# Two token-conditioned layers: ternary weights, then NF4 weights with LoRA

A Trainium2 kernel in raw Bass, and a series of changes to it. Each change is traced through the code, then its result is given.

The kernel walks 16 tiles of 128 rows through two layers, with one instruction stream per engine and explicit semaphores between them. The tensor engine transposes each input tile, multiplies it with the layer's weights and then with a per-token mixing matrix, while the scalar and vector engines split fp32 operands into a rounded part and a remainder. Layer 0 uses ternary weights `T0` with a column scale from the mean absolute weight. During layer 0 the engines also build the layer 1 weights, from NF4 codes expressed as maxima of lines plus a LoRA product of `loraA` and `loraB`. The gpsimd engine adds biases, forms remainders and scales the NF4 levels, and the sync engine issues most of the loads and all the stores.

## The inputs

The reference program's inputs, by name, type and shape:

~~~text
x: float32 [32, 64, 1024]
itok_B_0_15: int32 [32]
L0_cond_weights: float32 [16, 64, 64]
L0_ffn_w: float32 [1024, 1024]
L0_ffn_b: float32 [1024]
L1_cond_weights: float32 [16, 64, 64]
L1_ffn_q_weight: int32 [1024, 1024]
L1_ffn_q_scale: float32 [16384]
L1_ffn_bias: float32 [1024]
L1_ffn_lora_A: float32 [8, 1024]
L1_ffn_lora_B: float32 [1024, 8]
~~~

## The kernel

This version passes the check below.

~~~python
from contextlib import ExitStack
import numpy as np
import concourse.bass as bass
from concourse import mybir
F32 = mybir.dt.float32
F32R = mybir.dt.float32r
I32 = mybir.dt.int32
I8 = mybir.dt.int8
ALU = mybir.AluOpType
ACT = mybir.ActivationFunctionType
P = 128
BANK = 512
THRESHOLD = 0.05
LORA_SCALING = 32.0 / 8.0
NF4_LEVELS = [-1.0, -0.6961928009986877, -0.5250730514526367, -0.39491748809814453,
              -0.28444138169288635, -0.18477343022823334, -0.09105003625154495, 0.0,
              0.07958029955625534, 0.16093020141124725, 0.24611230194568634, 0.33791524171829224,
              0.44070982933044434, 0.5626170039176941, 0.7229568362236023, 1.0]
NF4_ZERO = 7
def line_through(a, level_a, b, level_b):
    f = np.float32
    want = (f(level_a), f(level_b))
    def near(v):
        up = down = f(v)
        yield up
        for _ in range(200):
            up, down = np.nextafter(up, f(9)), np.nextafter(down, f(-9))
            yield up
            yield down
    for slope in near((float(level_b) - float(level_a)) / (b - a)):
        for offset in near(float(level_a) - a * float(slope)):
            if all(f(q * float(slope) + float(offset)) == w for q, w in zip((a, b), want)):
                return float(slope), float(offset)
    raise ValueError("no such line")
def nf4_lines():
    lv = [np.float32(x) for x in NF4_LEVELS]
    z = NF4_ZERO
    above = [line_through(k, lv[z + k], k + 1, lv[z + k + 1]) for k in (1, 3, 5, 7)]
    below = [line_through(-k, -lv[z - k], -k - 1, -lv[z - k - 1]) for k in (1, 3, 5)]
    below.append((-0.5, 1.0 - 0.5 * z))
    for q in range(16):
        d = q - z
        up = max(0.0, *(np.float32(d * s + o) for s, o in above))
        down = max(0.0, *(np.float32(d * s + o) for s, o in below))
        assert np.float32(up) - np.float32(down) == lv[q]
    return above, below
def build(nc, x, itok, mix0, w0, b0, mix1, q_weight, q_scale, b1, lora_a, lora_b, out):
    B, C, T = x.shape
    NCOND = mix0.shape[0]
    G = q_scale.shape[0] * 64 // T // T * (T // 64)
    R = lora_a.shape[0]
    NT = B * C // P
    KB = T // P
    NH = T // BANK
    HB = KB // NH
    ND = KB * NH
    GH = G // NH
    NL = 4
    NC = NL - 1
    LR = 2
    assert C * 2 == P and NH == 2 and ND == NT and G == 16 and R == 8
    above, below = nf4_lines()
    x_v = x.rearrange("(t s) c f -> t (s c) f", s=2)
    out_v = out.rearrange("(t s) c f -> t (s c) f", s=2)
    w0_v = w0.rearrange("(k p) o -> k p o", p=P)
    q_v = q_weight.rearrange("(o p) (h i) -> o h p i", p=P, h=NH)
    scale_v = q_scale.rearrange("(o p g) -> p o g", p=P, g=G)
    lora_b_v = lora_b.rearrange("(o p) r -> p o r", p=P)
    with ExitStack() as ctx:
        def sb(name, shape, dt):
            return ctx.enter_context(nc.sbuf_tensor(name, shape, dt))
        def ps(name, shape):
            return ctx.enter_context(nc.psum_tensor(name, shape, F32))
        def sem(name):
            return ctx.enter_context(nc.semaphore(name))
        X = sb("X", [P, NT, T], F32)
        xin = sb("xin", [P, 2, T], F32)
        T0 = sb("T0", [P, KB, T], F32R)
        Wh = sb("Wh", [P, KB, T], F32R)
        Wl = sb("Wl", [P, KB, T], F32R)
        hh = sb("hh", [P, 2, KB, P], F32R)
        hl = sb("hl", [P, 2, KB, P], F32R)
        ys = sb("ys", [P, BANK], F32)
        yh = sb("yh", [P, NH, BANK], F32R)
        yl = sb("yl", [P, NH, BANK], F32R)
        col_scale = sb("col_scale", [P, T], F32)
        bias = sb("bias", [P, T], F32)
        mix_raw = sb("mix_raw", [P, P], F32)
        mix_h = sb("mix_h", [P, 2, P], F32R)
        mix_l = sb("mix_l", [P, 2, P], F32R)
        loraA = sb("loraA", [P, T], F32R)
        loraB = sb("loraB", [P, T], F32R)
        scales = sb("scales", [P, KB, G], F32)
        ident = sb("ident", [P, P], F32)
        q_raw = sb("q_raw", [P, BANK], I32)
        q_mid = sb("q_mid", [P, 2, BANK], I8)
        side_p = sb("side_p", [P, 2, BANK], F32)
        side_n = sb("side_n", [P, BANK], F32)
        tok = sb("tok", [1, B], I32)
        def w_raw(k):
            return X[:, NT - KB + k, :]
        ones = X[:, 7, 0:P]
        a_raw = X[:, 6, :]
        b_wide = X[:, 5, :].rearrange("p (o r) -> p o r", o=KB)
        b_raw = X[:, 4, 0:KB * R].rearrange("p (o r) -> p o r", o=KB)
        xT = [ps(f"xT{h}", [P, HB, P]) for h in range(NH)]
        acc = [ps(f"acc{n}", [P, BANK]) for n in range(NH)]
        z = ps("z", [P, BANK])
        wT = ps("wT", [P, HB, P])
        line = [ps(f"line{j}", [P, BANK]) for j in range(LR)]
        wT_flat = wT[:, :, :].rearrange("p b c -> p (b c)")
        xT_flat = xT[1][:, :, :].rearrange("p b c -> p (b c)")
        col_sum = [wT_flat, xT_flat]
        s_tok = sem("s_tok")
        s_xin = [sem(f"s_xin{k}") for k in range(2)]
        s_win = [sem(f"s_win{k}") for k in range(KB)]
        s_mixin = sem("s_mixin")
        s_b0 = sem("s_b0")
        s_b1 = sem("s_b1")
        s_scales = sem("s_scales")
        s_ain = sem("s_ain")
        s_bin = sem("s_bin")
        s_qin = sem("s_qin")
        s_out = sem("s_out")
        s_zero = sem("s_zero")
        s_ident = sem("s_ident")
        s_fill = sem("s_fill")
        s_settled = sem("s_settled")
        s_xb = sem("s_xb")
        s_xT = sem("s_xT")
        s_hh = sem("s_hh")
        s_hl = sem("s_hl")
        s_acc = sem("s_acc")
        s_ys = sem("s_ys")
        s_yh = sem("s_yh")
        s_ylt0 = sem("s_ylt0")
        s_yl0 = sem("s_yl0")
        s_yl1 = sem("s_yl1")
        s_mixh = sem("s_mixh")
        s_mixl = sem("s_mixl")
        s_z = sem("s_z")
        s_zs = sem("s_zs")
        s_res = sem("s_res")
        s_neg = sem("s_neg")
        s_T0 = sem("s_T0")
        s_sign = sem("s_sign")
        s_abs = sem("s_abs")
        s_abs2 = sem("s_abs2")
        s_sum = sem("s_sum")
        s_colsum = sem("s_colsum")
        s_colscale = sem("s_colscale")
        s_ah = sem("s_ah")
        s_al = sem("s_al")
        s_b4 = sem("s_b4")
        s_bT = sem("s_bT")
        s_loraB = sem("s_loraB")
        s_qmid = sem("s_qmid")
        s_line = sem("s_line")
        s_max = sem("s_max")
        s_lev = sem("s_lev")
        s_wn = sem("s_wn")
        s_wT = sem("s_wT")
        s_Wh = sem("s_Wh")
        s_Wl = sem("s_Wl")
        LAST = 2 * NT - 1
        abs_order = [k ^ 1 for k in range(KB)]
        def need(eng, s, v):
            if not isinstance(v, int) or v > 0:
                eng.wait_ge(s, v)
        def tile_of(g, layer):
            return X[:, bass.ds(g - layer * NT, 1), :].rearrange("p a f -> p (a f)")
        def half_of(g, layer, n):
            return tile_of(g, layer)[:, n * BANK:(n + 1) * BANK]
        def exists(g):
            return not isinstance(g, int) or 0 <= g <= LAST
        def layer_of(g, layer):
            return g // NT if isinstance(g, int) else layer
        def has_piece(d, layer):
            return 0 <= d < ND if isinstance(d, int) else layer == 0
        def steps(eng, one, loop, start=None):
            for layer in range(2):
                first = layer * NT
                if start and layer == 0:
                    start()
                else:
                    one(first, 0, layer)
                    one(first + 1, 1, layer)
                with eng.Fori(first // 2 + 1, (first + NT) // 2 - 1) as i:
                    loop["i"] = i
                    for parity in range(2):
                        one(2 * i + parity, parity, layer)
                one(first + NT - 2, 0, layer)
                one(first + NT - 1, 1, layer)
        def half_index(g, off, parity, loop):
            if isinstance(g, int):
                return (g + off) // 2
            return loop["i"] + (parity + off) // 2
        block = ctx.enter_context(nc.Block())
        @block.sync
        def _(sp):
            loop = {}
            def load_x(g, parity, layer):
                need(sp, s_xT, NH * (g - 1))
                need(sp, s_xb, g - 1)
                if layer == 0:
                    src = x_v[bass.ds(g, 1)].rearrange("a p f -> p (a f)")
                else:
                    sp.wait_ge(s_res, NH * (g - NT + 1))
                    src = tile_of(g, layer)
                sp.dma_start(xin[:, parity, :], src).then_inc(s_xin[parity], 16)
            def load_mix(g, layer):
                need(sp, s_mixl, g)
                table = mix1 if layer else mix0
                for s in range(2):
                    c = sp.value_load(tok[0:1, bass.ds(2 * (g - layer * NT) + s, 1)],
                                      min_val=0, max_val=NCOND - 1)
                    sp.dma_start(mix_raw[s * C:(s + 1) * C, s * C:(s + 1) * C],
                                 table[bass.ds(c, 1)].rearrange("a c d -> c (a d)")
                                 ).then_inc(s_mixin, 16)
            def load_q(d, o, parity):
                need(sp, s_qmid, d)
                sp.dma_start(q_raw[:, :], q_v[bass.ds(o, 1), parity].rearrange("a p i -> p (a i)")
                             ).then_inc(s_qin, 16)
            def store(g):
                sp.wait_ge(s_res, NH * (g + 1))
                sp.dma_start(out_v[bass.ds(g - NT, 1)].rearrange("a p f -> p (a f)"),
                             tile_of(g, 1)).then_inc(s_out, 16)
            load_x(0, 0, 0)
            for k in range(KB):
                sp.dma_start(w_raw(k), w0_v[k]).then_inc(s_win[k], 16)
                if k == 1:
                    sp.dma_start(tok[:, :], itok.rearrange("(a b) -> a b", a=1)).then_inc(s_tok, 16)
            load_x(1, 1, 0)
            load_q(0, 0, 0)
            sp.wait_ge(s_tok, 16)
            sp.wait_ge(s_fill, 4)
            load_mix(0, 0)
            for r in range(4):
                sp.dma_start(a_raw[32 * r:32 * r + R, :], lora_a).then_inc(s_ain, 16)
            sp.dma_start(scales[:, :, :], scale_v).then_inc(s_scales, 16)
            def one(g, parity, layer):
                if exists(g + 2):
                    load_x(g + 2, parity, layer_of(g + 2, layer))
                if layer == 0 and isinstance(g, int) and g == NT - 2:
                    sp.wait_ge(s_xb, NT)
                    sp.dma_start(bias[:, :], b1.rearrange("(a f) -> a f", a=1).to_broadcast([P, T])
                                 ).then_inc(s_b1, 16)
                if exists(g + 1):
                    load_mix(g + 1, layer_of(g + 1, layer))
                if layer == 0 and not (isinstance(g, int) and g + 1 >= ND):
                    load_q(g + 1, half_index(g, 1, parity, loop), 1 - parity)
                if layer == 1 and not (isinstance(g, int) and g - 2 < NT):
                    store(g - 2)
            steps(sp, one, loop)
            store(LAST - 1)
            store(LAST)
            sp.wait_ge(s_out, 16 * NT)
        @block.gpsimd
        def _(pool):
            loop = {}
            def settle():
                pool.sem_inc(s_settled, 1)
            def add_bias(g, parity, layer):
                pool.wait_ge(s_xin[parity], 16 * ((g // 2 if isinstance(g, int) else loop["gi"])
                                                  + 1))
                if isinstance(g, int) and g == 0:
                    pool.wait_ge(s_b0, 16)
                if isinstance(g, int) and g == NT:
                    pool.wait_ge(s_b1, 16)
                settle()
                pool.tensor_tensor(tile_of(g, layer), xin[:, parity, :], bias[:, :], ALU.add
                                   ).then_inc(s_xb, 1)
            def low_y(g, n):
                pool.wait_ge(s_yh, NH * g + n + 1)
                settle()
                pool.tensor_tensor(yl[:, n, :], ys[:, :], yh[:, n, :].bitcast(F32), ALU.subtract
                                   ).then_inc(s_yl0, 1)
            def weight(d, parity, o):
                lev = side_p[:, parity, :]
                pool.wait_ge(s_max, 2 * NC * (d + 1))
                settle()
                pool.tensor_tensor(lev, lev, side_n[:, :], ALU.subtract).then_inc(s_lev, 1)
                pool.wait_ge(s_lev, d + 1)
                settle()
                sc = scales[:, bass.ds(o, 1), parity * GH:(parity + 1) * GH].rearrange(
                    "p a g -> p (a g)").unsqueeze(2).to_broadcast([P, GH, BANK // GH])
                lev3 = lev.rearrange("p (g i) -> p g i", g=GH)
                pool.tensor_tensor(lev3, lev3, sc, ALU.mult).then_inc(s_wn, 1)
            pool.memset(ident[:, :], 0.0).then_inc(s_zero, 1)
            pool.wait_ge(s_zero, 1)
            pool.affine_select(out=ident[:, :], in_=ident[:, :], compare_op=ALU.not_equal, fill=1.0,
                               base=0, pattern=[[-1, P]], channel_multiplier=1).then_inc(s_ident, 1)
            add_bias(0, 0, 0)
            for j in range(1, KB - 1):
                pool.wait_ge(s_abs, j + 1)
                if j == KB - 2:
                    pool.wait_ge(s_abs2, 1)
                if j == 1:
                    pool.tensor_tensor(col_scale[:, :], w_raw(abs_order[0]), w_raw(abs_order[1]),
                                       ALU.add).then_inc(s_sum, 1)
                else:
                    pool.wait_ge(s_sum, j - 1)
                    pool.tensor_tensor(col_scale[:, :], col_scale[:, :], w_raw(abs_order[j]),
                                       ALU.add).then_inc(s_sum, 1)
            pool.wait_ge(s_scales, 16)
            def one(g, parity, layer):
                if exists(g + 1):
                    loop["gi"] = half_index(g, 1, parity, loop)
                    add_bias(g + 1, 1 - parity, layer_of(g + 1, layer))
                if layer == 0:
                    if not (isinstance(g, int) and g == 0):
                        low_y(g, 0)
                    weight(g, parity, half_index(g, 0, parity, loop))
                    if not (isinstance(g, int) and g == 0):
                        low_y(g, 1)
            steps(pool, one, loop)
        @block.scalar
        def _(act):
            loop = {}
            def high_x(g, parity):
                for h in range(NH):
                    act.wait_ge(s_xT, NH * g + h + 1)
                    if h == 0:
                        need(act, s_acc, NH * (g - 1))
                    act.activation(hh[:, parity, h * HB:(h + 1) * HB, :], xT[h][:, :, :], ACT.Copy
                                   ).then_inc(s_hh, 1)
            def high_mix(g, parity):
                act.wait_ge(s_mixin, 32 * (g + 1))
                need(act, s_z, NH * (g - 1))
                act.activation(mix_h[:, parity, :], mix_raw[:, :], ACT.Copy).then_inc(s_mixh, 1)
            def high_y(g, n, layer):
                m = NH * g + n
                need(act, s_z, m - 1)
                if layer == 0 and not (isinstance(g, int) and g == 0):
                    act.wait_ge(s_ys, m - NH + 1)
                    src = ys[:, :]
                else:
                    act.wait_ge(s_acc, m + 1)
                    src = acc[n][:, :]
                act.activation(yh[:, n, :], src, ACT.Copy).then_inc(s_yh, 1)
            def lines(d, parity, start, stop):
                if start == 0:
                    act.wait_ge(s_qin, 16 * (d + 1))
                    need(act, s_line, 2 * NL * (d - 1))
                    act.activation(q_mid[:, parity, :], q_raw[:, :], ACT.Copy,
                                   bias=-float(NF4_ZERO)).then_inc(s_qmid, 1)
                    act.wait_ge(s_qmid, d + 1)
                for number in range(start, stop):
                    side, j = divmod(number, NL)
                    slope, offset = (above, below)[side][j]
                    if j == 0 and side == 0:
                        need(act, s_wT, d - 1)
                        dst = side_p[:, parity, :]
                    elif j == 0:
                        need(act, s_lev, d)
                        dst = side_n[:, :]
                    else:
                        c = NC * side + j - 1
                        need(act, s_max, 2 * NC * d + c - LR + 1)
                        if isinstance(d, int) and d == 0:
                            act.wait_ge(s_loraB, NH)
                        dst = line[c % LR][:, :]
                    act.activation(dst, q_mid[:, parity, :], ACT.Copy, scale=slope, bias=offset
                                   ).then_inc(s_line, 1)
            def high_w(d, parity, o):
                act.wait_ge(s_wT, d + 1)
                act.activation(Wh[:, parity * HB:(parity + 1) * HB, bass.ds(o * P, P)], wT[:, :, :],
                               ACT.Copy).then_inc(s_Wh, 1)
            act.dma_start(b_raw, lora_b_v).then_inc(s_bin, 16)
            act.dma_start(bias[:, :], b0.rearrange("(a f) -> a f", a=1).to_broadcast([P, T])
                          ).then_inc(s_b0, 16)
            high_x(0, 0)
            for k in abs_order:
                if k % 2:
                    act.wait_ge(s_win[k], 16)
                    act.activation(T0[:, k, :], w_raw(k), ACT.Sign).then_inc(s_sign, 1)
                    act.wait_ge(s_sign, k // 2 + 1)
                else:
                    act.wait_ge(s_T0, k + 1)
                act.activation(w_raw(k), w_raw(k), ACT.Abs).then_inc(s_abs, 1)
                if k == KB - 1:
                    high_x(1, 1)
            def start():
                for n in range(NH):
                    high_y(0, n, 0)
                high_x(2, 0)
                high_mix(0, 0)
                for h in range(NH):
                    act.wait_ge(s_bT, h + 1)
                    act.activation(loraB[:, h * BANK:(h + 1) * BANK], line[h][:, :], ACT.Copy
                                   ).then_inc(s_loraB, 1)
                lines(0, 0, 0, 6)
                for n in range(NH):
                    act.wait_ge(s_colsum, n + 1)
                    act.activation(col_scale[:, n * BANK:(n + 1) * BANK], col_sum[n], ACT.Copy,
                                   scale=1.0 / T).then_inc(s_colscale, 1)
                lines(0, 0, 6, 8)
                act.wait_ge(s_ain, 64)
                act.activation(loraA[:, :], a_raw, ACT.Copy).then_inc(s_ah, 1)
                high_mix(1, 1)
                lines(1, 1, 0, 1)
                high_y(1, 0, 0)
                lines(1, 1, 1, 6)
                high_w(0, 0, 0)
                lines(1, 1, 6, 8)
                high_y(1, 1, 0)
            def one(g, parity, layer):
                if exists(g + 1):
                    high_x(g + 1, 1 - parity)
                high_mix(g, parity)
                if layer == 0:
                    lines(g, parity, 0, 4)
                high_y(g, 0, layer)
                if layer == 0:
                    lines(g, parity, 4, 6)
                if has_piece(g - 1, layer):
                    high_w(g - 1, 1 - parity, half_index(g, -1, parity, loop))
                if layer == 0:
                    lines(g, parity, 6, 8)
                high_y(g, 1, layer)
            steps(act, one, loop, start)
        @block.vector
        def _(dve):
            loop = {}
            def low_mix(g, parity):
                dve.wait_ge(s_mixh, g + 1)
                dve.tensor_tensor(mix_l[:, parity, :], mix_raw[:, :],
                                  mix_h[:, parity, :].bitcast(F32), ALU.subtract
                                  ).then_inc(s_mixl, 1)
            def low_x(g, parity):
                for h in range(NH):
                    dve.wait_ge(s_hh, NH * g + h + 1)
                    blocks = slice(h * HB, (h + 1) * HB)
                    dve.tensor_tensor(hl[:, parity, blocks, :], xT[h][:, :, :],
                                      hh[:, parity, blocks, :].bitcast(F32), ALU.subtract
                                      ).then_inc(s_hl, 1)
            def leave_y(g, n, layer):
                m = NH * g + n
                if isinstance(g, int) and g == 0:
                    dve.wait_ge(s_yh, n + 1)
                    dve.tensor_tensor(yl[:, n, :], acc[n][:, :], yh[:, n, :].bitcast(F32),
                                      ALU.subtract).then_inc(s_ylt0, 1)
                elif layer == 0:
                    dve.wait_ge(s_acc, m + 1)
                    need(dve, s_yl0, m - NH)
                    if isinstance(g, int) and g == 1:
                        dve.wait_ge(s_colscale, n + 1)
                    dve.tensor_tensor(ys[:, :], acc[n][:, :],
                                      col_scale[:, n * BANK:(n + 1) * BANK], ALU.mult
                                      ).then_inc(s_ys, 1)
                else:
                    dve.wait_ge(s_yh, m + 1)
                    dve.tensor_tensor(yl[:, n, :], acc[n][:, :], yh[:, n, :].bitcast(F32),
                                      ALU.subtract).then_inc(s_yl1, 1)
            def result(g, n, layer):
                dve.wait_ge(s_z, NH * g + n + 1)
                dve.wait_ge(s_xb, g + 1)
                t = half_of(g, layer, n)
                dve.tensor_tensor(t, t, z[:, :], ALU.add).then_inc(s_res, 1)
            def scale_z(n):
                dve.wait_ge(s_z, n + 1)
                dve.wait_ge(s_colscale, n + 1)
                dve.tensor_tensor(z[:, :], z[:, :], col_scale[:, n * BANK:(n + 1) * BANK],
                                  ALU.mult).then_inc(s_zs, 1)
                dve.wait_ge(s_zs, n + 1)
            def maxima(d, parity, start, stop):
                for c in range(start, stop):
                    side, j = divmod(c, NC)
                    dst = side_n[:, :] if side else side_p[:, parity, :]
                    dve.wait_ge(s_line, 2 * NL * d + NL * side + j + 2)
                    if j == 0:
                        ins = dve.scalar_tensor_tensor(dst, dst, 0.0, line[c % LR][:, :],
                                                       ALU.max, ALU.max)
                    else:
                        dve.wait_ge(s_max, 2 * NC * d + c)
                        ins = dve.tensor_tensor(dst, dst, line[c % LR][:, :], ALU.max)
                    ins.then_inc(s_max, 1)
            def low_w(d, parity, o):
                dve.wait_ge(s_Wh, d + 1)
                part = (slice(None), slice(parity * HB, (parity + 1) * HB), bass.ds(o * P, P))
                dve.tensor_tensor(Wl[part], wT[:, :, :], Wh[part].bitcast(F32), ALU.subtract
                                  ).then_inc(s_Wl, 1)
            for where, value in ((X[:, 5, :], 0.0), (mix_raw[:, :], 0.0), (ones, 1.0),
                                 (a_raw, 0.0)):
                dve.memset(where, value).then_inc(s_fill, 1)
            dve.wait_ge(s_bin, 16)
            dve.wait_ge(s_fill, 1)
            dve.tensor_scalar(b_raw, b_raw, LORA_SCALING, None, ALU.mult).then_inc(s_b4, 1)
            dve.wait_ge(s_b4, 1)
            for c in (0, 64):
                dve.tensor_copy(b_wide[:, :, c:c + R].bitcast(F32R), b_raw).then_inc(s_b4, 1)
            dve.wait_ge(s_b4, 3)
            for c in (32, 96):
                dve.tensor_tensor(b_wide[:, :, c:c + R], b_raw, b_wide[:, :, 0:R],
                                  ALU.subtract).then_inc(s_b4, 1)
            for k in range(KB):
                if k % 2:
                    dve.wait_ge(s_abs, k)
                    dve.scalar_tensor_tensor(T0[:, k, :], w_raw(k), THRESHOLD,
                                             T0[:, k, :].bitcast(F32), ALU.is_ge, ALU.mult
                                             ).then_inc(s_T0, 1)
                else:
                    dve.wait_ge(s_win[k], 16)
                    dve.tensor_scalar(T0[:, k, :], w_raw(k), -THRESHOLD, None, ALU.is_le
                                      ).then_inc(s_neg, 1)
                    dve.wait_ge(s_neg, k // 2 + 1)
                    dve.scalar_tensor_tensor(T0[:, k, :], w_raw(k), THRESHOLD,
                                             T0[:, k, :].bitcast(F32), ALU.is_ge, ALU.subtract
                                             ).then_inc(s_T0, 1)
                if k == 0:
                    low_x(0, 0)
            low_x(1, 1)
            def start():
                for n in range(NH):
                    leave_y(0, n, 0)
                dve.wait_ge(s_abs, KB)
                dve.tensor_tensor(w_raw(abs_order[-2]), w_raw(abs_order[-2]),
                                  w_raw(abs_order[-1]), ALU.add).then_inc(s_abs2, 1)
                low_x(2, 0)
                low_mix(0, 0)
                maxima(0, 0, 0, 4)
                leave_y(1, 0, 0)
                scale_z(0)
                maxima(0, 0, 4, 5)
                result(0, 0, 0)
                maxima(0, 0, 5, 6)
                dve.wait_ge(s_ah, 1)
                dve.tensor_tensor(loraA[64:P, :], a_raw[64:P, :], loraA[64:P, :].bitcast(F32),
                                  ALU.subtract).then_inc(s_al, 1)
                low_mix(1, 1)
                maxima(1, 1, 0, 4)
                low_w(0, 0, 0)
                maxima(1, 1, 4, 6)
                leave_y(1, 1, 0)
                scale_z(1)
            def one(g, parity, layer):
                if exists(g - 2):
                    result(g - 2, 1, layer_of(g - 2, layer))
                if exists(g + 1):
                    low_x(g + 1, 1 - parity)
                low_mix(g, parity)
                if layer == 0:
                    maxima(g, parity, 0, 1)
                leave_y(g, 0, layer)
                if layer == 0:
                    maxima(g, parity, 1, 2)
                if exists(g - 1):
                    result(g - 1, 0, layer_of(g - 1, layer))
                if layer == 0:
                    maxima(g, parity, 2, 4)
                if has_piece(g - 1, layer):
                    low_w(g - 1, 1 - parity, half_index(g, -1, parity, loop))
                if layer == 0:
                    maxima(g, parity, 4, 6)
                leave_y(g, 1, layer)
            steps(dve, one, loop, start)
            result(LAST - 1, 1, 1)
            result(LAST, 0, 1)
            result(LAST, 1, 1)
        @block.tensor
        def _(pe):
            loop = {}
            def turn_x(g, parity):
                pe.wait_ge(s_xin[parity], 16 * ((g // 2 if isinstance(g, int) else loop["gi"]) + 1))
                need(pe, s_hl, NH * g)
                for k in range(KB):
                    mm = pe.transpose(xT[k // HB][:, k % HB, :], xin[:, parity, k * P:(k + 1) * P],
                                      ident[:, :])
                    if k % HB == HB - 1:
                        mm.then_inc(s_xT, 1)
            def main(g, n, parity, layer):
                cols = slice(n * BANK, (n + 1) * BANK)
                before = layer_of(g - 1, layer)
                if isinstance(g, int) and g == 1:
                    pe.wait_ge(s_ylt0, n + 1)
                elif before == 0:
                    pe.wait_ge(s_ys, NH * (g - 2) + n + 1)
                else:
                    pe.wait_ge(s_yl1, NH * (g - 1 - NT) + n + 1)
                if n == 0:
                    pe.wait_ge(s_hl, NH * (g + 1))
                if layer == 0:
                    terms = [(hh, T0), (hl, T0)]
                else:
                    terms = [(hh, Wh), (hl, Wh), (hh, Wl)]
                for k in range(KB):
                    if isinstance(g, int) and g == NT and k % HB == 0:
                        pe.wait_ge(s_Wl, ND // NH * (n + 1) - 1 + k // HB)
                    for j, (a, b) in enumerate(terms):
                        mm = pe.matmul(acc[n][:, :], a[:, parity, k, :], b[:, k, cols],
                                       start=(k == 0 and j == 0),
                                       stop=(k == KB - 1 and j == len(terms) - 1))
                mm.then_inc(s_acc, 1)
            def main_first():
                pe.wait_ge(s_hl, NH)
                for k in range(KB):
                    if k == KB - 2:
                        turn_x(1, 1)
                    pe.wait_ge(s_T0, k + 1)
                    for n in range(NH):
                        for a in (hh, hl):
                            mm = pe.matmul(acc[n][:, :], a[:, 0, k, :],
                                           T0[:, k, n * BANK:(n + 1) * BANK],
                                           start=(k == 0 and a is hh),
                                           stop=(k == KB - 1 and a is hl))
                        if k == KB - 1:
                            mm.then_inc(s_acc, 1)
            def mix(g, n, parity, layer):
                m = NH * g + n
                need(pe, s_res, m)
                if isinstance(g, int) and g == 0:
                    pe.wait_ge(s_ylt0, n + 1)
                elif layer == 0:
                    pe.wait_ge(s_yl0, m - NH + 1)
                else:
                    pe.wait_ge(s_yl1, m - NH * NT + 1)
                if n == 0:
                    pe.wait_ge(s_mixl, g + 1)
                pe.matmul(z[:, :], mix_h[:, parity, :], yh[:, n, :], start=True, stop=False)
                pe.matmul(z[:, :], mix_h[:, parity, :], yl[:, n, :], start=False, stop=False)
                pe.matmul(z[:, :], mix_l[:, parity, :], yh[:, n, :], start=False, stop=True
                          ).then_inc(s_z, 1)
            def turn_w(d, parity, o):
                pe.wait_ge(s_wn, d + 1)
                need(pe, s_Wl, d)
                for j in range(HB):
                    k = parity * HB + j
                    pe.matmul(wT[:, j, :], side_p[:, parity, j * P:(j + 1) * P], ident[:, :],
                              is_transpose=True, start=True, stop=False)
                    mm = pe.matmul(wT[:, j, :], loraA[:, k * P:(k + 1) * P],
                                   loraB[:, bass.ds(o * P, P)], start=False, stop=True)
                mm.then_inc(s_wT, 1)
            pe.wait_ge(s_ident, 1)
            turn_x(0, 0)
            pe.wait_ge(s_b4, 5)
            for o in range(KB):
                mm = pe.transpose(line[o // HB][:, o % HB * P:(o % HB + 1) * P], b_wide[:, o, :],
                                  ident[:, :])
                if o % HB == HB - 1:
                    mm.then_inc(s_bT, 1)
            def start():
                main_first()
                turn_x(2, 0)
                main(1, 0, 1, 0)
                pe.wait_ge(s_sum, KB - 2)
                pe.wait_ge(s_fill, 3)
                pe.wait_ge(s_hl, NH * 3)
                for n in range(NH):
                    pe.matmul(col_sum[n], ones, col_scale[:, n * BANK:(n + 1) * BANK],
                              start=True, stop=True).then_inc(s_colsum, 1)
                mix(0, 0, 0, 0)
                main(1, 1, 1, 0)
                mix(0, 1, 0, 0)
                pe.wait_ge(s_colscale, NH)
                pe.wait_ge(s_loraB, NH)
                pe.wait_ge(s_al, 1)
                turn_w(0, 0, 0)
            def one(g, parity, layer):
                if exists(g + 1):
                    loop["gi"] = half_index(g, 1, parity, loop)
                    turn_x(g + 1, 1 - parity)
                main(g, 0, parity, layer)
                if exists(g - 1):
                    mix(g - 1, 0, 1 - parity, layer_of(g - 1, layer))
                if has_piece(g - 1, layer):
                    turn_w(g - 1, 1 - parity, half_index(g, -1, parity, loop))
                main(g, 1, parity, layer)
                if exists(g - 1):
                    mix(g - 1, 1, 1 - parity, layer_of(g - 1, layer))
            steps(pe, one, loop, start)
            mix(LAST, 0, LAST % 2, 1)
            mix(LAST, 1, LAST % 2, 1)
def kernel(**inputs):
    import numpy as _np
    import concourse.bacc as _bacc
    from concourse import mybir as _mybir
    from concourse.bass_utils import run_bass_kernel_spmd as _run
    names = ["x", "itok_B_0_15", "L0_cond_weights", "L0_ffn_w", "L0_ffn_b", "L1_cond_weights",
             "L1_ffn_q_weight", "L1_ffn_q_scale", "L1_ffn_bias", "L1_ffn_lora_A", "L1_ffn_lora_B"]
    nc = _bacc.Bacc("TRN2", target_bir_lowering=False, num_devices=1, dynamic_dma_scratch_size=1024)
    arrays, args = {}, []
    for name in names:
        a = _np.ascontiguousarray(inputs[name])
        arrays[f"in_{name}"] = a
        args.append(nc.dram_tensor(f"in_{name}", a.shape, _mybir.dt.from_np(a.dtype),
                                   kind="ExternalInput").ap())
    shape = arrays["in_x"].shape
    args.append(nc.dram_tensor("out_0", shape, _mybir.dt.float32, kind="ExternalOutput").ap())
    build(nc, *args)
    r = _run(nc, [arrays], core_ids=[0])
    return r.results[0]["out_0"]
~~~

## The check

Each version is built for the chip and then run in the instruction-level simulator with its race detector on. The run must end, and the outputs must be finite and agree with the reference within bounds. A version can fail by a data race (a PSUM bank conflict among them), a semaphore race, a deadlock, NaN or inf, wrong values, a read of memory that it has not written, or a refusal by the build. The simulator fills memory that was never written with NaN and refuses most reads of bytes that still belong to an earlier tile.

## Change 1, to the kernel above

~~~diff
--- before.py
+++ after.py
@@ -307,6 +307,10 @@
                 if exists(g + 1):
                     loop["gi"] = half_index(g, 1, parity, loop)
                     add_bias(g + 1, 1 - parity, layer_of(g + 1, layer))
+                if isinstance(g, int) and g == 0:
+                    pool.wait_ge(s_ah, 1)
+                    pool.tensor_tensor(loraA[64:P, :], a_raw[64:P, :], loraA[64:P, :].bitcast(F32),
+                                       ALU.subtract).then_inc(s_al, 1)
                 if layer == 0:
                     if not (isinstance(g, int) and g == 0):
                         low_y(g, 0)
@@ -389,14 +393,15 @@
                     act.wait_ge(s_bT, h + 1)
                     act.activation(loraB[:, h * BANK:(h + 1) * BANK], line[h][:, :], ACT.Copy
                                    ).then_inc(s_loraB, 1)
-                lines(0, 0, 0, 6)
+                lines(0, 0, 0, 3)
+                act.wait_ge(s_ain, 64)
+                act.activation(loraA[:, :], a_raw, ACT.Copy).then_inc(s_ah, 1)
+                lines(0, 0, 3, 6)
                 for n in range(NH):
                     act.wait_ge(s_colsum, n + 1)
                     act.activation(col_scale[:, n * BANK:(n + 1) * BANK], col_sum[n], ACT.Copy,
                                    scale=1.0 / T).then_inc(s_colscale, 1)
                 lines(0, 0, 6, 8)
-                act.wait_ge(s_ain, 64)
-                act.activation(loraA[:, :], a_raw, ACT.Copy).then_inc(s_ah, 1)
                 high_mix(1, 1)
                 lines(1, 1, 0, 1)
                 high_y(1, 0, 0)
@@ -520,13 +525,9 @@
                 low_mix(0, 0)
                 maxima(0, 0, 0, 4)
                 leave_y(1, 0, 0)
+                maxima(0, 0, 4, 6)
                 scale_z(0)
-                maxima(0, 0, 4, 5)
                 result(0, 0, 0)
-                maxima(0, 0, 5, 6)
-                dve.wait_ge(s_ah, 1)
-                dve.tensor_tensor(loraA[64:P, :], a_raw[64:P, :], loraA[64:P, :].bitcast(F32),
-                                  ALU.subtract).then_inc(s_al, 1)
                 low_mix(1, 1)
                 maxima(1, 1, 0, 4)
                 low_w(0, 0, 0)
~~~

The change moves the in-place subtraction on `loraA[64:P, :]` from the vector block to the gpsimd block, issues the copy into `loraA` earlier on the scalar engine, and puts `maxima(0, 0, 4, 6)` ahead of `scale_z(0)`. Two things are to be checked: whether the gpsimd subtraction is correctly ordered with the `add_bias` and `weight` instructions around it, and whether `s_ah` and `s_al` order copy, subtraction and `turn_w` on `loraA`.

In step 0 the gpsimd stream issues `add_bias(1, 1, 0)`, which reads `xin` and `bias` over 128 partitions and brings `s_xb` to 2. The new `tensor_tensor` follows, with operands that start at partition 64. The Q7 cores take sixteen partitions each, counted from an operand's first, so partitions 64–79 fall to core 4 in the first instruction and to core 0 in the second. The Trainium skill (GPSIMD Engine Reference) states that a core starts the next instruction once its own share is done.

Between the two stands only `pool.wait_ge(s_ah, 1)`. The copy behind `s_ah` depends on `add_bias(0, 0, 0)` through `load_x(2, 0, 0)`, but on nothing that waits for `s_xb` at 2. Core 0 can read partitions 64–79 while core 4 still reads them, and two cores reading the same sixteen partitions at once can corrupt data. The subtraction and `weight` form a second such pair, without a wait on `s_al`, but they issue later.

On `loraA`, one copy raises `s_ah` to 1, the subtraction raises `s_al` to 1, and `turn_w` follows `pe.wait_ge(s_al, 1)`. That chain holds; the gpsimd pair remains a race.

Verdict: it fails with a data race.

Result: the version failed with a data race.

~~~text
RaceCondition: Serialization hazard (Pool instruction with Q7 core 4 reading SBUF partitions 64-79 then Pool instruction with Q7 core 0 reading SBUF partitions 64-79): the earlier instruction is Pool instruction #15 and engine Pool is only synchronized with Pool instructions through #13 when the current instruction issues; two Q7 cores both reading, or both writing, the same 16 SBUF partitions at the same time can corrupt data and hang the Pool engine (seen on trn2 hardware). Make the Pool engine wait for the earlier instruction's completion before it issues the current one.
Earlier instruction:
I-665 :  PL TensorTensor out=[dt.float32@X_set+1024:[[16384, 128], [1, 1024]]] in=[dt.float32@xin_set+1024:[[2048, 128], [1, 1024]], dt.float32@bias_set:[[1024, 128], [1, 1024]]] op=AluOpType.add  update:S[s_xb]++1
Current instruction:
[cut]
~~~

## Change 2, to the kernel above

~~~diff
--- before.py
+++ after.py
@@ -389,7 +389,10 @@
                     act.wait_ge(s_bT, h + 1)
                     act.activation(loraB[:, h * BANK:(h + 1) * BANK], line[h][:, :], ACT.Copy
                                    ).then_inc(s_loraB, 1)
-                lines(0, 0, 0, 6)
+                lines(0, 0, 0, 3)
+                act.wait_ge(s_ain, 64)
+                act.activation(loraA[:, :], a_raw, ACT.Copy).then_inc(s_ah, 1)
+                lines(0, 0, 3, 6)
                 for n in range(NH):
                     act.wait_ge(s_colsum, n + 1)
                     act.activation(col_scale[:, n * BANK:(n + 1) * BANK], col_sum[n], ACT.Copy,
~~~

The change adds, between two parts of `lines(0, 0, 0, 6)`, a wait on `s_ain` and a copy of `a_raw` into `loraA` that increments `s_ah`; the later copy stays in place. Two things are to be checked: whether the early wait on `s_ain` can be met at that point of the scalar stream, and whether every scalar write of `loraA` is complete before the vector subtraction that waits for `s_ah` at 1.

The four loads that bring `s_ain` to 64 are issued by the sync engine after `sp.wait_ge(s_tok, 16)`, `sp.wait_ge(s_fill, 4)` and `load_mix(0, 0)`. A load raises `s_tok`, the four memsets at the head of the vector block raise `s_fill`, and `need(sp, s_mixl, 0)` emits no wait. None of this depends on the scalar stream, so the early wait can be met.

Two scalar instructions now write all of `loraA`. The early copy brings `s_ah` to 1, and the one after `lines(0, 0, 6, 8)` brings it to 2. The vector subtraction stands behind `maxima(0, 0, 5, 6)`, where c = 5 waits for `s_line` at 0 + 4 + 2 + 2 = 8, and behind `dve.wait_ge(s_ah, 1)`.

The eighth increment of `s_line` is the last activation of `lines(0, 0, 6, 8)`, and the late copy comes after it with its `s_ain` wait already met. No line waits for `s_ah` at 2. The subtraction therefore reads and rewrites `loraA[64:P, :]` while the late copy may be writing it: a data race, and if the copy lands last those rows lose their remainders.

Verdict: it fails with a data race.

Result: the version failed with a data race.

~~~text
RaceCondition: Single-core race (core 0)
READ(loraA) without proper synchronization with prior op WRITE(loraA) which is Activation instruction #38, but this READ is only synchronized with Activation instructions through #37.
Prior Instruction I-936 : ACT Activation wait:S[s_ain]>=64 out=[dt.float32r@loraA_set:[[1024, 128], [1, 1024]]] in=[dt.float32@X_set+6144:[[16384, 128], [1, 1024]], 0, 1, 0] func=ActivationFunctionType.Copy  update:S[s_ah]++1
Current Instruction I-1406 : DVE TensorTensor wait:S[s_ah]>=1 out=[dt.float32r@loraA_set+65536:[[1024, 64], [1, 1024]]] in=[dt.float32@X_set+1054720:[[16384, 64], [1, 1024]], dt.float32@loraA_set+65536:[[1024, 64], [1, 1024]]] op=AluOpType.subtract  update:S[s_al]++1
~~~

## Change 3, to the kernel above

~~~diff
--- before.py
+++ after.py
@@ -307,6 +307,11 @@
                 if exists(g + 1):
                     loop["gi"] = half_index(g, 1, parity, loop)
                     add_bias(g + 1, 1 - parity, layer_of(g + 1, layer))
+                if isinstance(g, int) and g == 0:
+                    pool.wait_ge(s_xb, 2)
+                    pool.wait_ge(s_ah, 1)
+                    pool.tensor_tensor(loraA[64:P, :], a_raw[64:P, :], loraA[64:P, :].bitcast(F32),
+                                       ALU.subtract).then_inc(s_al, 1)
                 if layer == 0:
                     if not (isinstance(g, int) and g == 0):
                         low_y(g, 0)
@@ -389,14 +394,15 @@
                     act.wait_ge(s_bT, h + 1)
                     act.activation(loraB[:, h * BANK:(h + 1) * BANK], line[h][:, :], ACT.Copy
                                    ).then_inc(s_loraB, 1)
-                lines(0, 0, 0, 6)
+                lines(0, 0, 0, 3)
+                act.wait_ge(s_ain, 64)
+                act.activation(loraA[:, :], a_raw, ACT.Copy).then_inc(s_ah, 1)
+                lines(0, 0, 3, 6)
                 for n in range(NH):
                     act.wait_ge(s_colsum, n + 1)
                     act.activation(col_scale[:, n * BANK:(n + 1) * BANK], col_sum[n], ACT.Copy,
                                    scale=1.0 / T).then_inc(s_colscale, 1)
                 lines(0, 0, 6, 8)
-                act.wait_ge(s_ain, 64)
-                act.activation(loraA[:, :], a_raw, ACT.Copy).then_inc(s_ah, 1)
                 high_mix(1, 1)
                 lines(1, 1, 0, 1)
                 high_y(1, 0, 0)
@@ -520,13 +526,9 @@
                 low_mix(0, 0)
                 maxima(0, 0, 0, 4)
                 leave_y(1, 0, 0)
+                maxima(0, 0, 4, 6)
                 scale_z(0)
-                maxima(0, 0, 4, 5)
                 result(0, 0, 0)
-                maxima(0, 0, 5, 6)
-                dve.wait_ge(s_ah, 1)
-                dve.tensor_tensor(loraA[64:P, :], a_raw[64:P, :], loraA[64:P, :].bitcast(F32),
-                                  ALU.subtract).then_inc(s_al, 1)
                 low_mix(1, 1)
                 maxima(1, 1, 0, 4)
                 low_w(0, 0, 0)
~~~

The change moves the `loraA[64:P, :]` subtraction to the gpsimd block behind waits on `s_xb` and `s_ah`, copies `a_raw` into `loraA` earlier, and runs `maxima(0, 0, 4, 6)` before `scale_z(0)`. Two things are to be checked: whether the gpsimd subtraction is correctly ordered with the gpsimd instructions before and after it, and whether its read of `a_raw` ends before `add_bias` writes `X[:, 6, :]`.

`add_bias(0, 0, 0)` and `add_bias(1, 1, 0)` are the first two increments of `s_xb`, so `pool.wait_ge(s_xb, 2)` orders the subtraction behind both. After it, `weight` waits for `s_max` at 6, calls `settle()` and reads `side_p` and `side_n` over 128 partitions. The six increments come from `maxima(0, 0, 0, 4)` and `maxima(0, 0, 4, 6)`, fed by `s_line`; neither stream waits on `s_al`. `settle()` raises `s_settled`, on which no line waits.

The cores take sixteen partitions each from an operand's first, so 64–79 belong to core 0 in the subtraction and to core 4 in `weight`. The Trainium skill (GPSIMD Engine Reference) states that consecutive instructions are no barrier between cores. Core 4 can read those partitions while core 0 still does, and two cores reading the same sixteen partitions at once can corrupt data.

`add_bias` writes `X[:, 6, :]` from step 5. In step 1, `weight` waits for `s_max` at 12, whose last two increments follow `low_w(0, 0, 0)`, hence `s_Wh`, `turn_w(0, 0, 0)` and `s_al` at 1. That place holds, but the subtraction and the first `weight` race.

Verdict: it fails with a data race.

Result: the version failed with a data race.

~~~text
RaceCondition: Serialization hazard (Pool instruction with Q7 core 0 reading SBUF partitions 64-79 then Pool instruction with Q7 core 4 reading SBUF partitions 64-79): the earlier instruction is Pool instruction #16 and engine Pool is only synchronized with Pool instructions through #15 when the current instruction issues; two Q7 cores both reading, or both writing, the same 16 SBUF partitions at the same time can corrupt data and hang the Pool engine (seen on trn2 hardware). Make the Pool engine wait for the earlier instruction's completion before it issues the current one.
Earlier instruction:
I-668 :  PL TensorTensor wait:S[s_ah]>=1 out=[dt.float32r@loraA_set+65536:[[1024, 64], [1, 1024]]] in=[dt.float32@X_set+1054720:[[16384, 64], [1, 1024]], dt.float32@loraA_set+65536:[[1024, 64], [1, 1024]]] op=AluOpType.subtract  update:S[s_al]++1
[cut]
~~~

## Change 4, to the kernel above

~~~diff
--- before.py
+++ after.py
@@ -307,6 +307,12 @@
                 if exists(g + 1):
                     loop["gi"] = half_index(g, 1, parity, loop)
                     add_bias(g + 1, 1 - parity, layer_of(g + 1, layer))
+                if isinstance(g, int) and g == 0:
+                    pool.wait_ge(s_xb, 2)
+                    pool.wait_ge(s_ah, 1)
+                    pool.tensor_tensor(loraA[64:P, :], a_raw[64:P, :], loraA[64:P, :].bitcast(F32),
+                                       ALU.subtract).then_inc(s_al, 1)
+                    pool.wait_ge(s_al, 1)
                 if layer == 0:
                     if not (isinstance(g, int) and g == 0):
                         low_y(g, 0)
~~~

The change adds to the gpsimd block, at step 0, a subtraction on `loraA[64:P, :]` between waits on `s_xb`, `s_ah` and `s_al`, and leaves the scalar and vector blocks as they were. Two things are to be checked: whether `loraA[64:P, :]` holds `a_raw` minus its rounded copy, with its writes ordered, when `turn_w` reads it, and whether `s_ah` can reach 1 while gpsimd has not reached `weight`.

One scalar copy fills `loraA` and brings `s_ah` to 1. Two subtractions now wait for that value: the new gpsimd one, and the vector one behind `maxima(0, 0, 5, 6)`. Each computes `a_raw[64:P, :]` minus `loraA[64:P, :]` in place and adds 1 to `s_al`. The new gpsimd waits ahead of its subtraction concern its own `s_xb` and the scalar copy; the vector waits in `maxima(0, 0, 5, 6)` and directly ahead of its subtraction concern `s_line`, `s_max` and `s_ah`. Neither subtraction waits for the other, so gpsimd reads `loraA` while the vector engine may be writing it. `pe.wait_ge(s_al, 1)` also passes after only one of the two. Even one after the other, the second would subtract the remainder from `a_raw` and leave roughly the rounded copy.

The scalar stream reaches its copy with `s_max` at 4, which `maxima(0, 0, 0, 4)` supplies, and `s_colsum` at 2, which needs `s_sum` at 6, raised before gpsimd step 0. `weight` raises `s_settled`, on which no line waits, `s_wn`, on which only `turn_w` waits, and `s_lev`, and `need(act, s_lev, 0)` emits no wait. So `s_ah` reaches 1, nothing blocks, and the two subtractions meet as a data race.

Verdict: it fails with a data race.

Result: the version failed with a data race.

~~~text
RaceCondition: Single-core race (core 0)
READ(loraA) without proper synchronization with prior op WRITE(loraA) which is DVE instruction #41, but this READ is only synchronized with DVE instructions through #35.
Prior Instruction I-1408 : DVE TensorTensor wait:S[s_ah]>=1 out=[dt.float32r@loraA_set+65536:[[1024, 64], [1, 1024]]] in=[dt.float32@X_set+1054720:[[16384, 64], [1, 1024]], dt.float32@loraA_set+65536:[[1024, 64], [1, 1024]]] op=AluOpType.subtract  update:S[s_al]++1
Current Instruction I-668 :  PL TensorTensor wait:S[s_ah]>=1 out=[dt.float32r@loraA_set+65536:[[1024, 64], [1, 1024]]] in=[dt.float32@X_set+1054720:[[16384, 64], [1, 1024]], dt.float32@loraA_set+65536:[[1024, 64], [1, 1024]]] op=AluOpType.subtract  update:S[s_al]++1
~~~

## Change 5, to the kernel above

~~~diff
--- before.py
+++ after.py
@@ -307,6 +307,12 @@
                 if exists(g + 1):
                     loop["gi"] = half_index(g, 1, parity, loop)
                     add_bias(g + 1, 1 - parity, layer_of(g + 1, layer))
+                if isinstance(g, int) and g == 0:
+                    pool.wait_ge(s_xb, 2)
+                    pool.wait_ge(s_ah, 1)
+                    pool.tensor_tensor(loraA[64:P, :], a_raw[64:P, :], loraA[64:P, :].bitcast(F32),
+                                       ALU.subtract).then_inc(s_al, 1)
+                    pool.wait_ge(s_al, 1)
                 if layer == 0:
                     if not (isinstance(g, int) and g == 0):
                         low_y(g, 0)
@@ -389,14 +395,15 @@
                     act.wait_ge(s_bT, h + 1)
                     act.activation(loraB[:, h * BANK:(h + 1) * BANK], line[h][:, :], ACT.Copy
                                    ).then_inc(s_loraB, 1)
-                lines(0, 0, 0, 6)
+                lines(0, 0, 0, 3)
+                act.wait_ge(s_ain, 64)
+                act.activation(loraA[:, :], a_raw, ACT.Copy).then_inc(s_ah, 1)
+                lines(0, 0, 3, 6)
                 for n in range(NH):
                     act.wait_ge(s_colsum, n + 1)
                     act.activation(col_scale[:, n * BANK:(n + 1) * BANK], col_sum[n], ACT.Copy,
                                    scale=1.0 / T).then_inc(s_colscale, 1)
                 lines(0, 0, 6, 8)
-                act.wait_ge(s_ain, 64)
-                act.activation(loraA[:, :], a_raw, ACT.Copy).then_inc(s_ah, 1)
                 high_mix(1, 1)
                 lines(1, 1, 0, 1)
                 high_y(1, 0, 0)
@@ -520,13 +527,9 @@
                 low_mix(0, 0)
                 maxima(0, 0, 0, 4)
                 leave_y(1, 0, 0)
+                maxima(0, 0, 4, 6)
                 scale_z(0)
-                maxima(0, 0, 4, 5)
                 result(0, 0, 0)
-                maxima(0, 0, 5, 6)
-                dve.wait_ge(s_ah, 1)
-                dve.tensor_tensor(loraA[64:P, :], a_raw[64:P, :], loraA[64:P, :].bitcast(F32),
-                                  ALU.subtract).then_inc(s_al, 1)
                 low_mix(1, 1)
                 maxima(1, 1, 0, 4)
                 low_w(0, 0, 0)
~~~

The change moves the `loraA[64:P, :]` subtraction to the gpsimd block, with waits before and after it, copies `a_raw` into `loraA` earlier, and runs `maxima(0, 0, 4, 6)` before `scale_z(0)`. Two things are to be checked: whether the new orders of `lines`, `maxima` and `scale_z` leave every wait satisfiable, and whether `s_xb`, `s_ah` and `s_al` order the subtraction against all other accesses to `loraA` and `a_raw`.

With `LR = 2`, line numbers 3, 5, 6 and 7 wait for `s_max` at 1, 2, 3 and 4, and maxima c = 0 to 5 wait for `s_line` at 2, 3, 4, 6, 7 and 8. `maxima(0, 0, 0, 4)` needs lines 0 to 5; the copy among them waits only for the loads behind `s_ain`. `maxima(0, 0, 4, 6)` needs lines 6 and 7, which follow `s_colsum` at 2. That needs `main(1, 0, 1, 0)`, `s_sum` at 6 and `s_hl` at 6, none of which depends on `scale_z(0)`. The first wait on the `s_res` behind `scale_z(0)` is in `mix(0, 1, 0, 0)`, after the column sums. Every wait can be met.

`s_ain` at 64 completes `a_raw` before the copy, and `s_ah` at 1 completes the copy before the subtraction. `s_xb` at 2 means both earlier `add_bias` instructions have ended on every core. `pool.wait_ge(s_al, 1)` then holds `weight`, and the later `add_bias` into `X[:, 6, :]`, until the subtraction ends. It is the only increment of `s_al`, so `pe.wait_ge(s_al, 1)` covers `turn_w`.

Verdict: it passes the check.

Result: the version passed the check.

## Change 6, on top of change 5

~~~diff
--- before.py
+++ after.py
@@ -163,7 +163,8 @@
         s_Wh = sem("s_Wh")
         s_Wl = sem("s_Wl")
         LAST = 2 * NT - 1
-        abs_order = [k ^ 1 for k in range(KB)]
+        sign_chunks = [2, 4, 6]
+        abs_order = [0, 2, 1, 4, 3, 6, 5, 7]
         def need(eng, s, v):
             if not isinstance(v, int) or v > 0:
                 eng.wait_ge(s, v)
@@ -377,15 +378,15 @@
                           ).then_inc(s_b0, 16)
             high_x(0, 0)
             for k in abs_order:
-                if k % 2:
+                if k in sign_chunks:
                     act.wait_ge(s_win[k], 16)
                     act.activation(T0[:, k, :], w_raw(k), ACT.Sign).then_inc(s_sign, 1)
-                    act.wait_ge(s_sign, k // 2 + 1)
+                    act.wait_ge(s_sign, sign_chunks.index(k) + 1)
                 else:
                     act.wait_ge(s_T0, k + 1)
+                if k == abs_order[-1]:
+                    high_x(1, 1)
                 act.activation(w_raw(k), w_raw(k), ACT.Abs).then_inc(s_abs, 1)
-                if k == KB - 1:
-                    high_x(1, 1)
             def start():
                 for n in range(NH):
                     high_y(0, n, 0)
@@ -501,8 +502,8 @@
                 dve.tensor_tensor(b_wide[:, :, c:c + R], b_raw, b_wide[:, :, 0:R],
                                   ALU.subtract).then_inc(s_b4, 1)
             for k in range(KB):
-                if k % 2:
-                    dve.wait_ge(s_abs, k)
+                if k in sign_chunks:
+                    dve.wait_ge(s_abs, abs_order.index(k) + 1)
                     dve.scalar_tensor_tensor(T0[:, k, :], w_raw(k), THRESHOLD,
                                              T0[:, k, :].bitcast(F32), ALU.is_ge, ALU.mult
                                              ).then_inc(s_T0, 1)
@@ -510,7 +511,7 @@
                     dve.wait_ge(s_win[k], 16)
                     dve.tensor_scalar(T0[:, k, :], w_raw(k), -THRESHOLD, None, ALU.is_le
                                       ).then_inc(s_neg, 1)
-                    dve.wait_ge(s_neg, k // 2 + 1)
+                    dve.wait_ge(s_neg, k + 1 - sum(c < k for c in sign_chunks))
                     dve.scalar_tensor_tensor(T0[:, k, :], w_raw(k), THRESHOLD,
                                              T0[:, k, :].bitcast(F32), ALU.is_ge, ALU.subtract
                                              ).then_inc(s_T0, 1)
~~~

The change gives the Sign path to chunks 2, 4 and 6, reorders `abs_order`, recomputes the waits on `s_sign`, `s_abs` and `s_neg`, and places `high_x(1, 1)` before the last Abs. Two things are to be checked: whether each count on `s_abs`, `s_T0` and `s_neg` covers the chunk its waiter touches, and whether the scalar, vector and tensor streams can all advance through `high_x(1, 1)`.

The scalar order is 0, 2, 1, 4, 3, 6, 5, 7, so `abs_order.index(k) + 1` is 2, 4 and 6 for chunks 2, 4 and 6, and covers each chunk's Sign and Abs. Chunks 0, 1, 3, 5 and 7 raise `s_neg` to 1 through 5, and `k + 1 - sum(c < k for c in sign_chunks)` yields 1, 2, 3, 4 and 5. The vector engine takes chunks in ascending order, so `s_T0` at `k + 1` ends its reads of a plain chunk before the in-place Abs. The gpsimd sums take positions 0 to 6 of `abs_order` with `s_abs` at `j + 1`; position 7 enters through the vector add behind `s_abs` at 8.

The vector waits for `s_abs` at 2, 4 and 6 need `s_T0` no further than 1, 2 and 4 on the scalar side, all earlier in the vector stream. `high_x(1, 1)` needs `s_xT` at 4 from `turn_x(1, 1)`, which the tensor engine issues after `s_T0` at 6. `s_T0` at 8 needs neither `high_x(1, 1)` nor the last Abs. `low_x(1, 1)` then gets `s_hh` at 4, and all three streams advance.

Verdict: it passes the check.

Result: the version passed the check.

## Change 7, on top of change 6

~~~diff
--- before.py
+++ after.py
@@ -598,7 +598,7 @@
             def main_first():
                 pe.wait_ge(s_hl, NH)
                 for k in range(KB):
-                    if k == KB - 2:
+                    if k == KB - 3:
                         turn_x(1, 1)
                     pe.wait_ge(s_T0, k + 1)
                     for n in range(NH):
~~~

The change makes `main_first` issue `turn_x(1, 1)` before chunk `KB - 3` instead of before chunk `KB - 2`. Two things are to be checked: whether the waits of `turn_x(1, 1)` on `s_xin[1]` and `s_hl` can be met before the tensor engine consumes chunk `KB - 3`, and whether all reads of the earlier contents of `xT` are complete when the transposes write it.

`turn_x(1, 1)` waits for `s_xin[1]` at 16 and for `s_hl` at 2. The load behind `s_xin[1]` is `load_x(1, 1, 0)`, whose two `need` values are 0, so it is issued without a wait. `s_hl` at 2 is already demanded by `pe.wait_ge(s_hl, NH)` at the head of `main_first`. Ahead of chunk 5 the tensor engine has passed `s_T0` at 5, and the vector and scalar streams reach `s_T0` at 8 without `s_xT` beyond 2. Both waits can be met and no stream is held back.

The earlier contents of `xT` are tile 0, read by `high_x(0, 0)` and `low_x(0, 0)`. Each half of `low_x` waits for the matching `s_hh`, so `s_hl` at 2 means all four reads are complete. The copies of tile 1 go to `hh[:, 1]`, while `main_first` reads index 0. The open sums lie in `acc`; the eight PSUM tensors of 2 KiB fill the eight banks. The Trainium skill (PSUM — Partial Sum Buffer) confines the clearing of written bits to the bank written, so those sums keep accumulating.

Verdict: it passes the check.

Result: the version passed the check.
